# A change to a kernel

A Trainium2 kernel in Tile for eight cores. Each change is traced through the code before it is run; then its result is given, and at the end why.

## The inputs

From the reference program:

~~~python
kernel_name = 'mk_metaformer_d1_conv_nhwc512_r4_25d84a'
~~~

The reference program's inputs, by name, type and shape, before any split over the cores:

~~~text
x: bfloat16 [16, 16, 48, 128]
L0_conv_Wq: bfloat16 [128, 128]
L0_conv_Wk: bfloat16 [128, 128]
L0_conv_Wv: bfloat16 [128, 128]
L0_conv_Wo: bfloat16 [128, 128]
L0_conv_rel_pos_bias: bfloat16 [95, 8]
L0_conv_particle_rel_pos_bias: bfloat16 [31, 8]
L0_ffn_Wg: bfloat16 [128, 8]
L0_ffn_W1: bfloat16 [8, 128, 512]
L0_ffn_b1: bfloat16 [8, 512]
L0_ffn_W2: bfloat16 [8, 512, 128]
L0_ffn_b2: bfloat16 [8, 128]
~~~

## The kernel

This version passes the check below. Parts that the changes do not touch are left out, as marked.

~~~python
import math
import concourse.bass as bass
import concourse.tile as tile
from concourse import mybir
from concourse.masks import make_identity
BF = mybir.dt.bfloat16
F32 = mybir.dt.float32
ALU = mybir.AluOpType
ACTF = mybir.ActivationFunctionType
NB = 2
T, N, C = 48, 16, 128
L = T * N
TL, TG = 6, 8
NI = 12
MASK = -1.0e30
def input_shard_spec():
    return {"x": (("core_a", "core_b", "hbm"), None, None, None)}
def kernel(tc: tile.TileContext, ins: dict, outs: list) -> None:
    nc = tc.nc
    x, out = ins["x"], outs[0]
    Wq, Wk, Wv, Wo = (ins["L0_conv_" + n] for n in ("Wq", "Wk", "Wv", "Wo"))
    rel, prel = ins["L0_conv_rel_pos_bias"], ins["L0_conv_particle_rel_pos_bias"]
    Wg, W1, b1, W2, b2 = (ins["L0_ffn_" + n] for n in ("Wg", "W1", "b1", "W2", "b2"))
    from contextlib import ExitStack
    with ExitStack() as ctx:
        const = ctx.enter_context(tc.sbuf_pool(name="const", bufs=1))
        work = ctx.enter_context(tc.sbuf_pool(name="work", bufs=2))
        ppool = ctx.enter_context(tc.sbuf_pool(name="ppool", bufs=5))
        hpool = ctx.enter_context(tc.sbuf_pool(name="hpool", bufs=3))
        ps_big = ctx.enter_context(tc.psum_pool(name="ps_big", bufs=2))
        ps_acc = ctx.enter_context(tc.psum_pool(name="ps_acc", bufs=1))
        ps_m = ctx.enter_context(tc.psum_pool(name="ps_m", bufs=1))
        m_count = [0]
        ET = mybir.EngineType
        ctx.enter_context(tc.manual_schedule(engines={ET.PE, ET.Activation, ET.DVE, ET.Pool}))
        def m_tile(shape, dtype, name):
            m_count[0] += 1
            return ps_m.tile(shape, dtype, name=name, tag=f"m{m_count[0] % 2}")
        X = const.tile([128, NB, L], BF, name="X")
        def load_x(eng, b):
            eng.dma_start(out=X[:, b, :], in_=x[b].rearrange("n (tg tl) c -> tg n (tl c)", tl=TL))
        wq = const.tile([128, 128], BF, name="wq")
        wk = const.tile([128, 128], BF, name="wk")
        wv = const.tile([128, 128], BF, name="wv")
        Tt = const.tile([128, T, 8], BF, name="Tt")
        Pt = const.tile([128, N, 8], BF, name="Pt")
        ra, pa = rel[:, :], prel[:, :]
        def load_tables(eng, h0):
            eng.dma_start(out=Tt[h0 + 16:h0 + 64].rearrange("p t h -> p (t h)"),
                          in_=bass.AP(ra.tensor, ra.offset, [[8, 48], [1, 384]]))
            eng.dma_start(out=Pt[h0:h0 + 16].rearrange("p t h -> p (t h)"),
                          in_=bass.AP(pa.tensor, pa.offset, [[8, 16], [1, 128]]))
        warm = const.tile([128, 512], BF, name="warm")
# ... lines 54 to 63 left out
        woa = const.tile([128, 2, 128], BF, name="woa")
        wg = const.tile([128, 8], BF, name="wg")
        b2r = const.tile([8, 128], BF, name="b2r")
        w1 = const.tile([128, 8, 512], BF, name="w1")
        w1raw = const.tile([128, 8, 512], BF, name="w1raw")
        w1last = const.tile([128, 8, 512], BF, name="w1last")
        w2 = const.tile([128, 32, 128], BF, name="w2")
        w1f = w1[:].rearrange("p e f -> p (e f)")
        def late_loads():
            for a in range(4):
                nc.sync.dma_start(out=woa[32 * a:32 * a + 16, :, :],
                                  in_=Wo[:, :].rearrange("(g a e) c -> a e g c", g=2, a=4)[a])
            nc.sync.dma_start(out=wg[:], in_=Wg[:, :])
            nc.sync.dma_start(out=b2r[:], in_=b2[:, :])
            wl = W1[:, 127, :]
            nc.sync.dma_start(out=w1last[:], in_=bass.AP(wl.tensor, wl.offset, [[0, 128], [128 * 512, 8], [1, 512]]))
            for e in range(0, 8, 4):
                nc.sync.dma_start(out=w1raw[:, e:e + 4, :], in_=W1[e:e + 4].rearrange("e d f -> d e f"))
            for e in range(0, 8, 4):
                nc.sync.dma_start(out=w2[:, 4 * e:4 * e + 16, :],
                                  in_=W2[e:e + 4].rearrange("e (i p) d -> p (e i) d", p=128))
        eps1 = const.tile([128, 1], F32, name="eps1")
        mhalf = const.tile([128, 6], F32, name="mhalf")
        ebase = const.tile([128, 6], F32, name="ebase")
        Et = const.tile([128, T], BF, name="Et")
        En = const.tile([128, N], BF, name="En")
        maskc = const.tile([128, 4], F32, name="maskc")
        sel4 = const.tile([128, 4], BF, name="sel4")
        onec = const.tile([128, 1], BF, name="onec")
# ... lines 93 to 97 left out
        ident = const.tile([128, 128], BF, name="ident")
        def half_consts(h0):
            hs = slice(h0, h0 + 64)
            nc.gpsimd.affine_select(out=Et[hs], in_=Et[hs], pattern=[[1, T]],
                                    compare_op=ALU.is_equal, fill=0.0, base=-63, channel_multiplier=1)
            nc.gpsimd.affine_select(out=En[hs], in_=En[hs], pattern=[[1, N]],
                                    compare_op=ALU.is_equal, fill=0.0, base=-15, channel_multiplier=1)
        def head_mask(h0):
            m = maskc[h0:h0 + 64]
            nc.gpsimd.affine_select(out=m, in_=m, pattern=[[-16, 4]],
                                    compare_op=ALU.is_ge, fill=0.0, base=0, channel_multiplier=1)
            nc.gpsimd.affine_select(out=m, in_=m, pattern=[[16, 4]],
                                    compare_op=ALU.is_ge, fill=0.0, base=15, channel_multiplier=-1)
        def causal(h0):
            hs = slice(h0, h0 + 64)
            nc.gpsimd.affine_select(out=Tt[hs], in_=Tt[hs], pattern=[[-1, T], [0, 8]],
                                    compare_op=ALU.is_ge, fill=MASK, base=63, channel_multiplier=-1)
        QA = [[const.tile([128, L], BF, name=f"qa{b}{g}") for g in range(2)] for b in range(NB)]
        KB = [[const.tile([128, 4, NI, 64], BF, name=f"kb{b}{g}") for g in range(2)] for b in range(NB)]
        VB = [const.tile([128, NI, 4, 64], BF, name=f"vb{b}") for b in range(NB)]
        qrows = [slice(0, 64), slice(64, 128)]
        brows = [slice(64, 128), slice(0, 64)]
        def onehot_rows(copy, g):
            r = brows[g]
            copy(out=QA[0][g][r].rearrange("p (t n) -> p t n", n=N),
                 in_=Et[r].unsqueeze(2).broadcast_to([64, T, N]))
            r = slice(r.start, r.start + 16)
            copy(out=QA[0][g][r].rearrange("p (t n) -> p t n", n=N),
                 in_=En[r].unsqueeze(1).broadcast_to([16, T, N]))
        def bias_rows(eng, g, i0, ni):
            r = brows[g]
            eng.tensor_tensor(
                out=KB[0][g][r, :, i0:i0 + ni, :].rearrange("p a i (tl n) -> p a (i tl) n", n=N),
                in0=Tt[r, 4 * i0:4 * (i0 + ni), 4 * g:4 * g + 4].rearrange("p t a -> p a t").unsqueeze(3).broadcast_to([64, 4, 4 * ni, N]),
                in1=Pt[r, :, 4 * g:4 * g + 4].rearrange("p n a -> p a n").unsqueeze(2).broadcast_to([64, 4, 4 * ni, N]),
                op=ALU.add)
        def vb_static(b, eng):
            eng.memset(VB[b][:], 0.0)
            for a2 in range(2):
                eng.memset(VB[b][64 * a2:64 * a2 + 64, :, :, 32 * a2 + 16:32 * a2 + 17], 1.0)
        def ln_stats(src, tg):
            st = work.tile([128, TL, 6], F32, name="st", tag="st" + tg)
            mv = work.tile([128, TL, 2], F32, name="mv", tag="mv" + tg)
            for tl in range(TL):
                nc.vector.bn_stats(out=st[:, tl, :], in_=src[:, tl, :])
            for tl in range(TL):
                nc.vector.bn_aggr(out=mv[:, tl, :], in_=st[:, tl, :])
            return mv
        def ln_rstd(mv, eps, tg):
            rs = work.tile([128, TL], F32, name="rs", tag="rs" + tg)
            ve = work.tile([128, TL], F32, name="ve", tag="ve" + tg)
            nc.vector.tensor_scalar(out=ve[:], in0=mv[:, :, 1], scalar1=eps, scalar2=None, op0=ALU.add)
            nc.gpsimd.tensor_tensor(out=rs[:], in0=ve[:], in1=mhalf[:], op=ALU.pow)
            return rs
        def ln_apply(src, dst, mv, rs):
            for tl in range(TL):
                nc.vector.tensor_scalar(out=dst[:, tl, :], in0=src[:, tl, :], scalar1=mv[:, tl, 0:1],
                                        scalar2=rs[:, tl:tl + 1], op0=ALU.subtract, op1=ALU.mult)
        def x_tok(b):
            return X[:, b, :].rearrange("p (tl c) -> p tl c", c=C)
        XT = [const.tile([128, L], BF, name=f"XT{b}") for b in range(NB)]
        kT = [const.tile([128, L], BF, name=f"kT{b}") for b in range(NB)]
        def make_xt(b, xn, after=None):
            pt = m_tile([128, TL, 128], BF, "pt")
            for tl in range(TL):
                nc.tensor.transpose(pt[:, tl, :], xn[:, tl, :], ident[:])
            if after is not None:
                after()
            for h in range(2):
                nc.vector.tensor_copy(
                    XT[b][:].rearrange("c (tg tl n) -> c tl tg n", tl=TL, n=N)[:, :, 4 * h:4 * h + 4],
                    pt[:].rearrange("c tl (tg n) -> c tl tg n", n=N)[:, :, 4 * h:4 * h + 4])
        def proj(b, w, h):
            p = m_tile([128, 384], F32, "pj")
            nc.tensor.matmul(p[:], lhsT=w[:], rhs=XT[b][:, 384 * h:384 * h + 384], start=True, stop=True)
            return p
        def k_out(b, p, h, c0=0, c1=384):
            nc.vector.tensor_copy(kT[b][:, 384 * h + c0:384 * h + c1], p[:, c0:c1])
        def q_out(b, p, h, g, eng):
            r = qrows[g]
            o, i = QA[b][g][r, 384 * h:384 * h + 384], p[r]
            if eng is nc.scalar:
                nc.scalar.mul(out=o, in_=i, mul=0.25)
            else:
                nc.vector.tensor_scalar(out=o, in0=i, scalar1=0.25, scalar2=None, op0=ALU.mult)
        def k_blocks(b, g, i0, ni, engs=None):
            r = qrows[g]
            for ua in range(4):
                eng = engs[ua] if engs else nc.vector
                eng.tensor_scalar(out=KB[b][g][r, ua, i0:i0 + ni, :],
                                  in0=kT[b][r, 64 * i0:64 * (i0 + ni)].rearrange("p (i k) -> p i k", k=64),
                                  scalar1=maskc[r, ua:ua + 1], scalar2=None, op0=ALU.mult)
        def v_proj(b, i0):
            pv = m_tile([128, 6, 4, 16], F32, "pv")
            for i in range(6):
                for a2 in range(2):
                    nc.tensor.matmul(pv[64 * a2:64 * a2 + 64, i], lhsT=XT[b][:, 64 * (i0 + i):64 * (i0 + i) + 64],
                                     rhs=wv[:].rearrange("c (p a e) -> c a p e", a=2, e=16)[:, a2],
                                     start=(i == 0), stop=(i == 5), skip_group_check=True)
            for a2 in range(2):
                r = slice(64 * a2, 64 * a2 + 64)
                nc.vector.tensor_copy(VB[b][r, i0:i0 + 6, :, 32 * a2:32 * a2 + 16], pv[r])
        last_exp = [None]
        NOSYNC = mybir.DependencyInfo(mybir.DependencyClass.NoSync, mybir.DependencyReason.DATA)
# ... lines 202 to 214 left out
        for t0 in range(0, total, 1024):
# ... lines 216 to 227 left out
        def s_step(b, g, tile_):
            t0, w, mine, _ = tile_
            S = ps_big.tile([128, 1024], F32, name="S", tag="big")
            P = ppool.tile([128, 1024], BF, name="P")
            for (p, n, i, u, q) in mine:
                for a2 in range(2):
                    rows = slice(64 * a2, 64 * a2 + 64)
                    nc.tensor.matmul(S[rows, p - t0:p - t0 + n], lhsT=KB[b][g][:, 2 * u + a2, i, :],
                                     rhs=QA[b][g][:, q:q + n], start=True, stop=True)
            last_exp[0] = nc.scalar.activation(out=P[:, :w], in_=S[:, :w], func=ACTF.Exp)
            return P
        def av_step(b, g, tile_, P, accs):
            t0, w, _, av = tile_
            for pc in av:
                p, n, i, u, q = pc
                hi = q >= 512
                q0 = q - 512 * hi
                nc.tensor.matmul(accs[hi][64 * u:64 * u + 64, q0:q0 + n], lhsT=VB[b][:, i, 2 * g + u, :],
                                 rhs=P[:, p - t0:p - t0 + n], start=first_k[(u, hi)] is pc,
                                 stop=last_k[(u, hi)] is pc, skip_group_check=True)
        YS = [[const.tile([128, L], BF, name=f"ys{b}{g}") for g in range(2)] for b in range(NB)]
        def attention_stream(order, stages):
            slots = [(b, g, j) for (b, g) in order for j in range(len(ptiles))]
            accs = {}
            pend = []
            acc1 = ps_acc.tile([128, 512], F32, name="acc1", tag="acc1")
            def flush():
                b, g, j, P = pend.pop(0)
                if j == 0:
                    accs[(b, g)] = [ps_acc.tile([128, 512], F32, name="acc0", tag="acc0"),
                                    acc1[:, 256 * g:256 * g + 256]]
                a = accs[(b, g)]
                av_step(b, g, ptiles[j], P, a)
                if j == lo_end:
                    nc.vector.tensor_copy(YS[b][g][:, 0:512], a[0][:])
                if j == len(ptiles) - 1:
                    nc.vector.tensor_copy(YS[b][g][:, 512:768], a[1])
            for k, (b, g, j) in enumerate(slots):
                P = s_step(b, g, ptiles[j])
                pend.append((b, g, j, P))
                if len(pend) > 2:
                    flush()
                for f in stages.get(k, ()):
                    f()
            while pend:
                flush()
        flag = const.tile([1, 1], mybir.dt.int32, name="flag")
        okc = const.tile([128, NB], F32, name="okc")
        okb = const.tile([128, NB], BF, name="okb")
        SAFE = float(NB * 48 * 128)
        def check(b, lt):
            lf = lt[:].rearrange("p g j a -> p (g j a)")
            ge = work.tile([128, 48], F32, name="ge")
            nc.vector.tensor_scalar(out=ge[:], in0=lf, scalar1=1e-25, scalar2=None, op0=ALU.is_ge)
            ok = work.tile([128, 48], F32, name="ok")
            nc.vector.scalar_tensor_tensor(out=ok[:], in0=lf, scalar=1e30, in1=ge[:],
                                           op0=ALU.is_le, op1=ALU.mult, accum_out=okc[:, b:b + 1])
            nc.vector.tensor_copy(okb[:, b:b + 1], okc[:, b:b + 1])
        def count_bad():
            pc = m_tile([1, 1], F32, "pc")
            for b in range(NB):
                nc.tensor.matmul(pc[:], lhsT=okb[:, b:b + 1], rhs=onec[:], start=(b == 0), stop=(b == NB - 1))
            nc.vector.tensor_scalar(out=flag[:], in0=pc[:], scalar1=-1.0, scalar2=SAFE, op0=ALU.mult, op1=ALU.add)
        selh = const.tile([4, 4, 64], BF, name="selh")
        def make_selh():
            nc.gpsimd.memset(selh[:], 1.0)
            nc.gpsimd.affine_select(out=selh[:], in_=selh[:], pattern=[[-1, 4], [0, 64]], compare_op=ALU.is_equal,
                                    fill=0.0, base=0, channel_multiplier=1)
        def attention_with_max(b):
            for g in range(2):
                mx = const.tile([128, 6, 4], F32, name="mx", tag="mx")
                nc.vector.memset(mx[:], -3.0e38)
                with tc.For_i(0, NI, 1) as i:
                    for j in range(6):
# ... lines 302 to 305 left out
                        m1 = work.tile([128, 4], F32, name="m1")
                        nc.vector.tensor_reduce(out=m1[:], in_=sp[:], axis=mybir.AxisListType.X, op=ALU.max)
                        nc.vector.tensor_tensor(out=mx[:, j, :], in0=mx[:, j, :], in1=m1[:], op=ALU.max)
                nm = work.tile([128, 6, 4], BF, name="nm")
# ... lines 310 to 313 left out
                nmt = const.tile([4, L], BF, name="nmt", tag="nmt")
                nc.vector.tensor_copy(nmt[:], pn[:])
                ya = const.tile([128, L], F32, name="ya", tag="ya")
                nc.vector.memset(ya[:], 0.0)
                with tc.For_i(0, NI, 1) as i:
                    kbi = work.tile([128, 4, 64], BF, name="kbi")
                    nc.vector.tensor_copy(kbi[:], KB[b][g][:, :, bass.ds(i, 1), :].rearrange("p a i k -> p a (i k)"))
                    vbi = work.tile([128, 4, 64], BF, name="vbi")
                    nc.vector.tensor_copy(vbi[:], VB[b][:, bass.ds(i, 1), :, :].rearrange("p i u k -> p (i u) k"))
                    for q0, q1 in ((0, 512), (512, L)):
                        acc = ps_acc.tile([128, 512], F32, name="gacc", tag="acc1")
                        for u in range(2):
                            S = m_tile([128, 512], F32, "fS")
                            P = work.tile([128, 512], BF, name="fP")
                            for a2 in range(2):
                                rows = slice(64 * a2, 64 * a2 + 64)
                                nc.tensor.matmul(S[rows, 0:q1 - q0],
                                                 lhsT=kbi[:, 2 * u + a2, :],
                                                 rhs=QA[b][g][:, q0:q1], start=True, stop=False)
# ... lines 333 to 335 left out
                            nc.tensor.matmul(acc[64 * u:64 * u + 64, 0:q1 - q0],
                                             lhsT=vbi[:, 2 * g + u, :],
                                             rhs=P[:, 0:q1 - q0], start=True, stop=True, skip_group_check=True)
                        nc.vector.tensor_tensor(out=ya[:, q0:q1], in0=ya[:, q0:q1], in1=acc[:, 0:q1 - q0], op=ALU.add)
                nc.vector.tensor_copy(YS[b][g][:], ya[:])
        X1B = const.tile([128, NB, TL, C], F32, name="X1B")
        b2b = const.tile([128, 128], F32, name="b2b")
        two = const.tile([8, 128], BF, name="two")
        def b2_sum():
            pb2 = m_tile([128, 128], F32, "pb2")
            nc.tensor.matmul(pb2[:], lhsT=two[:], rhs=b2r[:], start=True, stop=True)
            nc.vector.tensor_copy(b2b[:], pb2[:])
        def fold_w1(e):
            nc.gpsimd.tensor_tensor(out=w1[:, e, :], in0=w1raw[:, e, :], in1=w1last[:, e, :], op=ALU.subtract)
            if e == 7:
                nc.sync.dma_start(out=w1[127:128], in_=b1[:, :].unsqueeze(0))
        tiles = [(b, tl) for b in range(NB) for tl in range(TL)]
        sizes = [4, 4, 2, 1, 1]
        chunks = [tiles[sum(sizes[:k]):sum(sizes[:k + 1])] for k in range(len(sizes))]
        WT = [const.tile([128, 2, n, 128], BF, name=f"wt{c}") for c, n in enumerate(sizes)]
        def post(b):
            lt = m_tile([128, 2, 6, 4], F32, "lt")
            for g in range(2):
                for j in range(6):
                    nc.tensor.matmul(lt[:, g, j, :], lhsT=YS[b][g][:, 128 * j:128 * j + 128], rhs=sel4[:],
                                     start=(g == 0 and j == 0), stop=(g == 1 and j == 5), skip_group_check=True)
            check(b, lt)
            R = work.tile([128, 2, 6, 4], BF, name="R")
            with nc.allow_low_precision("softmax normalizer in bf16"):
                nc.vector.reciprocal(out=R[:], in_=lt[:])
            RX = work.tile([128, 2, 6, 4, 32], BF, name="RX")
            for g in range(2):
                nc.gpsimd.tensor_copy(RX[:, g], R[:, g].unsqueeze(3).broadcast_to([128, 6, 4, 32]))
            yield 3
            YN = [work.tile([128, L], BF, name=f"yn{g}") for g in range(2)]
            for g in range(2):
                for j0 in (0, 3):
                    rb = m_tile([128, 384], F32, "rb")
                    for j in range(3):
                        nc.tensor.matmul(rb[:, 128 * j:128 * j + 128],
                                         lhsT=RX[:, g, j0 + j].rearrange("p a e -> p (a e)"),
                                         rhs=ident[:], start=(j == 0), stop=(j == 2), skip_group_check=True)
                    cs = slice(128 * j0, 128 * j0 + 384)
                    hv = lambda ap: ap.rearrange("p (tg tl n) -> p tg tl n", tl=TL, n=N)
                    nc.vector.tensor_tensor(
                        out=YN[g][:].rearrange("p (tl tg n) -> p tg tl n", tl=TL, n=N)[:, 4 * (j0 // 3):4 * (j0 // 3) + 4],
                        in0=hv(YS[b][g][:, cs]), in1=hv(rb[:]), op=ALU.mult)
                yield 1
            X1 = work.tile([128, TL, C], F32, name="X1")
            for t0 in (0, 3):
                po = m_tile([128, 3, C], F32, "po")
                for j in range(3):
                    for g in range(2):
                        nc.tensor.matmul(po[:, j, :],
                                         lhsT=YN[g][:, 128 * (t0 + j):128 * (t0 + j) + 128],
                                         rhs=woa[:, g, :], start=(j == 0 and g == 0), stop=(j == 2 and g == 1),
                                         skip_group_check=True)
                nc.vector.tensor_tensor(out=X1[:, t0:t0 + 3, :],
                                        in0=X[:, b, :].rearrange("p (tl c) -> p tl c", c=C)[:, t0:t0 + 3, :],
                                        in1=po[:], op=ALU.add)
            yield 1
            mv = ln_stats(X1, "b")
            rs = ln_rstd(mv, 1e-5, "b")
            nc.gpsimd.tensor_tensor(out=X1B[:, b], in0=X1[:],
                                    in1=b2b[:].unsqueeze(1).broadcast_to([128, TL, C]), op=ALU.add)
            yield 3
            xn2 = work.tile([128, TL, C], BF, name="xn2")
            ln_apply(X1, xn2, mv, rs)
            yield 2
            pt = m_tile([128, TL, 128], BF, "pt2")
            for tl in range(TL):
                nc.tensor.transpose(pt[:, tl, :], xn2[:, tl, :], ident[:])
            XT2 = work.tile([128, TL, 128], BF, name="XT2")
            nc.vector.tensor_copy(XT2[:], pt[:])
            yield 1
            pg = m_tile([128, TL, 8], F32, "pg")
            for tl in range(TL):
                nc.tensor.matmul(pg[:, tl, :], lhsT=XT2[:, tl, :], rhs=wg[:], start=(tl == 0), stop=(tl == 5),
                                 skip_group_check=True)
            m8 = work.tile([128, TL, 8], F32, name="m8")
            for tl in range(TL):
                nc.vector.max(out=m8[:, tl, :], in_=pg[:, tl, :])
            d = work.tile([128, TL], F32, name="d")
            nc.vector.tensor_tensor(out=d[:], in0=m8[:, :, 1], in1=m8[:, :, 0], op=ALU.subtract)
            e = work.tile([128, TL], F32, name="e")
            if b == 0:
# ... lines 422 to 426 left out
            pp = work.tile([128, 2, TL], F32, name="pp")
# ... lines 428 to 430 left out
            wx = work.tile([128, 2, TL, C], BF, name="wx")
            nc.gpsimd.memset(wx[:, :, :, 127:128], 1.0)
            for c, ch in enumerate(chunks):
# ... lines 434 to 438 left out
                for j in range(nj):
                    for k in range(2):
                        nc.vector.tensor_scalar(out=wx[:, k, tl0 + j, 0:127], in0=xn2[:, tl0 + j, 0:127],
                                                scalar1=pp[:, k, tl0 + j:tl0 + j + 1], scalar2=None, op0=ALU.mult)
                yield 1 if nj < 4 else 2
                pw = m_tile([128, 2, nj, 128], BF, "pw")
                for k in range(2):
                    for j in range(nj):
                        nc.tensor.transpose(pw[:, k, j, :], wx[:, k, tl0 + j, :], ident[:])
                nc.vector.tensor_copy(WT[c][:, :, j0:j0 + nj, :], pw[:])
                yield 1
        def stepper(gen):
            wait = [0]
            def step():
                if wait[0] > 0:
                    wait[0] -= 1
                if wait[0] == 0:
                    wait[0] = next(gen, 10 ** 9)
            return step
        def out_chunk(c, acc):
            ch, nt = chunks[c], sizes[c]
            runs = []
            for j, (b, tl) in enumerate(ch):
                if runs and runs[-1][1] == b:
                    runs[-1][3] += 1
                else:
                    runs.append([j, b, tl, 1])
            O = const.tile([128, nt, C], BF, name=f"O{c}")
            for j, b, tl, n in runs:
                nc.vector.tensor_tensor(out=O[:, j:j + n, :], in0=acc[:, j:j + n, :],
                                        in1=X1B[:, b, tl:tl + n, :], op=ALU.add)
            every = const.tile([128, 8, nt, C], BF, name=f"every{c}")
            ev = every[:].rearrange("p r j c -> p r (j c)")
            with tc.collective(replica_groups=[list(range(8))], shared_outs=[every[:]], sems=1) as cc:
                (recv,) = cc.sems
                cc.remote_dma_broadcast_einops(ev, O[:].rearrange("p j c -> p (j c)"), remote_sem=recv, repeat="R p f -> S p R f")
                cc.wait_inc(recv, 16, acquire=[every[:]])
            for j, b, tl, n in runs:
                ov = out[:, :, :, :].rearrange("(r b) n (tg tl) c -> b tg n r tl c", b=2, tl=TL)[b]
                for r in range(8):
                    eng = nc.scalar if c == len(chunks) - 1 and r % 2 else nc.sync
                    eng.dma_start(out=ov[:, :, r, tl:tl + n, :], in_=every[:, r, j:j + n, :])
        K_CHECK = 5
        def ffn_stream(pre_check, at_check, fallback, stages):
            units = []
            for c, nt in enumerate(sizes):
                nh = 4 // nt
                units += [(c, h0, nh) for h0 in range(0, 32, nh)]
            accs = {}
            pend = []
            def front(c, h0, nh, H):
                nt = sizes[c]
                G = ps_big.tile([128, nh, 2, nt * 128], F32, name="G", tag="big")
                wv_ = WT[c][:].rearrange("p k j t -> p (k j t)")
                for h in range(nh):
                    gv = G[:, h].rearrange("p k t -> p (k t)")
                    for q in range(0, 256 * nt, 512):
                        q1 = min(q + 512, 256 * nt)
                        nc.tensor.matmul(gv[:, q:q1], lhsT=w1f[:, 128 * (h0 + h):128 * (h0 + h) + 128],
                                         rhs=wv_[:, q:q1], start=True, stop=True, skip_group_check=True)
                return nc.scalar.activation(out=H[:], in_=G[:], func=ACTF.Gelu)
            def back(c, h0, nh, H):
                nt = sizes[c]
                acc = accs[c]
                HS = hpool.tile([128, nh, nt * 128], BF, name="HS", tag="HS")
                nc.vector.tensor_tensor(out=HS[:], in0=H[:, :, 0, :], in1=H[:, :, 1, :], op=ALU.add)
                for h in range(nh):
                    for j in range(nt):
                        ht = h0 + h
                        nc.tensor.matmul(acc[:, j, :], lhsT=HS[:, h, 128 * j:128 * j + 128], rhs=w2[:, ht, :],
                                         start=(ht == 0 and j == 0), stop=(ht == 31 and j == nt - 1), skip_group_check=True)
            def new_h(c, nh):
                return hpool.tile([128, nh, 2, sizes[c] * 128], BF, name="H", tag="H")
            def flush():
                c, h0, nh, H = pend.pop(0)
                if h0 == 0:
                    accs[c] = ps_acc.tile([128, sizes[c], 128], F32, name="facc", tag=f"acc{c % 2}")
                back(c, h0, nh, H)
                if h0 + nh == 32:
                    out_chunk(c, accs[c])
            for k, (c, h0, nh) in enumerate(units):
                H = new_h(c, nh)
                gi = front(c, h0, nh, H)
                if k == 0:
                    tc.add_manual_dep(gi.ins, last_exp[0].ins.name, NOSYNC, reason="one table switch")
                pend.append((c, h0, nh, H))
                if len(pend) > 2:
                    flush()
                if k < len(pre_check):
                    pre_check[k]()
                if k == K_CHECK:
                    def redo():
                        n_back = k + 1 - len(pend)
                        for c2, h2, nh2 in units[:n_back]:
                            H2 = new_h(c2, nh2)
                            front(c2, h2, nh2, H2)
                            back(c2, h2, nh2, H2)
                        for p_ in pend:
                            front(*p_)
                    fallback(redo)
                elif k > K_CHECK:
                    stages()
            while pend:
                flush()
        junk = work.tile([128, 2], F32, name="junk")
        nc.scalar.activation(out=junk[:, 0:1], in_=eps1[:], func=ACTF.Sqrt)
        nc.gpsimd.memset(ident[:], 1.0)
        nc.gpsimd.affine_select(out=ident[:], in_=ident[:], pattern=[[-1, 128]], compare_op=ALU.is_equal,
# ... lines 547 to 550 left out
        causal(64)
        bias_rows(nc.gpsimd, 0, 2, 2)
        head_mask(64)
        causal(0)
        pwm = m_tile([128, 512], F32, "warmup")
        for k in range(12):
            nc.tensor.matmul(pwm[:], lhsT=warm[:, 0:128], rhs=warm[:], start=(k == 0), stop=(k == 11))
        vb_static(0, nc.vector)
        onehot_rows(nc.scalar.copy, 0)
        onehot_rows(nc.scalar.copy, 1)
        mv0 = ln_stats(x_tok(0), "a")
        sd0 = work.tile([128, TL], F32, name="sd0")
        nc.scalar.activation(out=sd0[:], in_=mv0[:, :, 1], func=ACTF.Sqrt, bias=eps1[:, 0:1])
        nc.scalar.activation(out=junk[:, 1:2], in_=eps1[:], func=ACTF.Exp)
        bias_rows(nc.vector, 0, 0, 2)
        rs0 = work.tile([128, TL], F32, name="rs0")
        nc.vector.reciprocal(out=rs0[:], in_=sd0[:])
        xn0 = work.tile([128, TL, C], BF, name="xn", tag="xn")
        ln_apply(x_tok(0), xn0, mv0, rs0)
        make_xt(0, xn0)
        pk = proj(0, wk, 0)
        pq0 = proj(0, wq, 0)
        k_out(0, pk, 0, 0, 128)
        q_out(0, pq0, 0, 0, nc.scalar)
        k_blocks(0, 0, 0, 2, (nc.vector, nc.vector, nc.gpsimd, nc.gpsimd))
        k_out(0, pk, 0, 128, 384)
        pq1 = proj(0, wq, 1)
        q_out(0, pq1, 1, 0, nc.scalar)
        bias_rows(nc.gpsimd, 0, 4, 3)
        bias_rows(nc.gpsimd, 0, 7, 3)
        bias_rows(nc.gpsimd, 0, 10, 2)
        for i0 in (0, 3, 6, 9):
            bias_rows(nc.gpsimd, 1, i0, 3)
        nc.gpsimd.memset(woa[:], 0.0)
        late_loads()
        for g in range(2):
            nc.sync.dma_start(out=QA[1][g][brows[g]], in_=QA[0][g][brows[g]])
            nc.sync.dma_start(out=KB[1][g][brows[g]], in_=KB[0][g][brows[g]])
        vb_static(1, nc.gpsimd)
        nc.gpsimd.affine_select(out=sel4[:], in_=sel4[:], pattern=[[-32, 4]],
                                compare_op=ALU.is_equal, fill=0.0, base=-16, channel_multiplier=1)
        nc.gpsimd.memset(two[:], 2.0)
        make_selh()
        st = {}
        def b1_xn():
            xn = work.tile([128, TL, C], BF, name="xn", tag="xn")
            ln_apply(x_tok(1), xn, st["mv"], st["rs"])
            st["xn"] = xn
        def b1_stats():
            mv = ln_stats(x_tok(1), "a")
            st.update(mv=mv, rs=ln_rstd(mv, 1e-6, "a"))
        def b1_q(h):
            p = proj(1, wq, h)
            for g in range(2):
                q_out(1, p, h, g, nc.vector)
        step0 = stepper(post(0))
        slots = {
            0: [lambda: k_blocks(0, 0, 2, 4), lambda: q_out(0, pq0, 0, 1, nc.vector), lambda: q_out(0, pq1, 1, 1, nc.vector)],
            1: [lambda: v_proj(0, 0)],
            2: [lambda: k_out(0, proj(0, wk, 1), 1), lambda: k_blocks(0, 0, 6, 6)],
            3: [lambda: v_proj(0, 6)],
            5: [lambda: k_blocks(0, 1, 0, 12)],
            6: [b1_stats],
            10: [b1_xn],
            13: [lambda: make_xt(1, st["xn"])],
            14: [lambda: k_out(1, proj(1, wk, 0), 0), lambda: k_out(1, proj(1, wk, 1), 1)],
            15: [lambda: b1_q(0)],
            16: [lambda: b1_q(1), lambda: k_blocks(1, 0, 0, 12)],
            18: [lambda: v_proj(1, 0)],
            19: [lambda: v_proj(1, 6)],
            21: [lambda: k_blocks(1, 1, 0, 12), b2_sum],
        }
        for e in range(8):
            slots.setdefault(8 + e, []).append(lambda e=e: fold_w1(e))
        for k in range(23, 40):
            slots.setdefault(k, []).append(step0)
        attention_stream([(0, 0), (0, 1), (1, 0), (1, 1)], slots)
        for _ in range(12):
            step0()
        def fallback(redo):
            bad = nc.values_load(flag[0:1, 0:1], min_val=0, max_val=int(SAFE))
            with tc.If(bad > 0, preferred_fallthrough_block=False):
                for b in range(NB):
                    attention_with_max(b)
                for _ in post(0):
                    pass
                redo()
        def check1():
            lt = m_tile([128, 2, 6, 4], F32, "lt")
            for g in range(2):
                for j in range(6):
                    nc.tensor.matmul(lt[:, g, j, :], lhsT=YS[1][g][:, 128 * j:128 * j + 128], rhs=sel4[:],
                                     start=(g == 0 and j == 0), stop=(g == 1 and j == 5), skip_group_check=True)
            check(1, lt)
        ffn_stream([lambda: None, check1, lambda: None, count_bad], None, fallback, stepper(post(1)))
~~~

## The check

Each version is built for the chip and then run in the instruction-level simulator with its race detector on. The run must end, and the outputs must be finite and agree with the reference within bounds. A version can fail by a data race, a semaphore race, a deadlock, NaN or inf, wrong values, a read of memory that it has not written, or a refusal by the build. The simulator fills memory that was never written with NaN and refuses most reads of bytes that still belong to an earlier tile. Tile gives a tile its slot at its first write; tiles of one tag take their slots in the order in which the code first writes them, while other ready work may be reordered; a deadlock over slots is found when the kernel is built. The race detector takes semaphore waits and drains, with what follows from them, as order. Queue order serves between TensorE's matmuls and transposes, except in the row-tile case below; on another engine it does not order a compute instruction's write after an earlier compute instruction's read, whatever the distance. It also counts as data races, when nothing orders them, two engines on one PSUM bank and 32-partition quadrant, reads included; two matmuls from different row tiles of one tiling mode into one bank and quadrant; and two Pool instructions in which different Q7 cores both read or both write the same 16 partitions, the cores being counted from each operand's start partition. A wait on an engine's compute instruction covers its earlier compute instructions. Most reads of SBUF or PSUM bytes last written under another tensor's name are refused, padding included.

## Change 1, to the kernel above

~~~diff
--- before.py
+++ after.py
@@ -26,19 +26,29 @@
         const = ctx.enter_context(tc.sbuf_pool(name="const", bufs=1))
         work = ctx.enter_context(tc.sbuf_pool(name="work", bufs=2))
         ppool = ctx.enter_context(tc.sbuf_pool(name="ppool", bufs=5))
-        hpool = ctx.enter_context(tc.sbuf_pool(name="hpool", bufs=3))
+        hpool = ctx.enter_context(tc.sbuf_pool(name="hpool", bufs=5))
         ps_big = ctx.enter_context(tc.psum_pool(name="ps_big", bufs=2))
         ps_acc = ctx.enter_context(tc.psum_pool(name="ps_acc", bufs=1))
         ps_m = ctx.enter_context(tc.psum_pool(name="ps_m", bufs=1))
         m_count = [0]
+        m_tags = [["m0", "m1"]]
+        def m_tile(shape, dtype, name):
+            m_count[0] += 1
+            return ps_m.tile(shape, dtype, name=name, tag=m_tags[0][m_count[0] % len(m_tags[0])])
+        halves = [True]
+        def mm(out, lhsT, rhs, start=True, stop=True):
+            for c0 in ((0, 64) if halves[0] else (0,)):
+                c = slice(c0, c0 + 64) if halves[0] else slice(0, 128)
+                nc.tensor.matmul(out[c], lhsT=lhsT[:, c], rhs=rhs, start=start, stop=stop, skip_group_check=True)
+        def tp(out, in_):
+            for c0 in ((0, 64) if halves[0] else (0,)):
+                c = slice(c0, c0 + 64) if halves[0] else slice(0, 128)
+                nc.tensor.transpose(out[c], in_[:, c], ident[:])
         ET = mybir.EngineType
         ctx.enter_context(tc.manual_schedule(engines={ET.PE, ET.Activation, ET.DVE, ET.Pool}))
-        def m_tile(shape, dtype, name):
-            m_count[0] += 1
-            return ps_m.tile(shape, dtype, name=name, tag=f"m{m_count[0] % 2}")
         X = const.tile([128, NB, L], BF, name="X")
         def load_x(eng, b):
-            eng.dma_start(out=X[:, b, :], in_=x[b].rearrange("n (tg tl) c -> tg n (tl c)", tl=TL))
+            eng.dma_start(out=X[:, b, :], in_=x[b].rearrange("n (tg tl) c -> (n tg) (tl c)", tl=TL))
         wq = const.tile([128, 128], BF, name="wq")
         wk = const.tile([128, 128], BF, name="wk")
         wv = const.tile([128, 128], BF, name="wv")
@@ -160,16 +170,16 @@
         def make_xt(b, xn, after=None):
             pt = m_tile([128, TL, 128], BF, "pt")
             for tl in range(TL):
-                nc.tensor.transpose(pt[:, tl, :], xn[:, tl, :], ident[:])
+                tp(pt[:, tl, :], xn[:, tl, :])
             if after is not None:
                 after()
             for h in range(2):
                 nc.vector.tensor_copy(
                     XT[b][:].rearrange("c (tg tl n) -> c tl tg n", tl=TL, n=N)[:, :, 4 * h:4 * h + 4],
-                    pt[:].rearrange("c tl (tg n) -> c tl tg n", n=N)[:, :, 4 * h:4 * h + 4])
-        def proj(b, w, h):
-            p = m_tile([128, 384], F32, "pj")
-            nc.tensor.matmul(p[:], lhsT=w[:], rhs=XT[b][:, 384 * h:384 * h + 384], start=True, stop=True)
+                    pt[:].rearrange("c tl (n tg) -> c tl tg n", n=N)[:, :, 4 * h:4 * h + 4])
+        def proj(b, w, h, out=None):
+            p = m_tile([128, 384], F32, "pj") if out is None else out
+            mm(p, w, XT[b][:, 384 * h:384 * h + 384])
             return p
         def k_out(b, p, h, c0=0, c1=384):
             nc.vector.tensor_copy(kT[b][:, 384 * h + c0:384 * h + c1], p[:, c0:c1])
@@ -250,16 +260,15 @@
             slots = [(b, g, j) for (b, g) in order for j in range(len(ptiles))]
             accs = {}
             pend = []
-            acc1 = ps_acc.tile([128, 512], F32, name="acc1", tag="acc1")
+            acc = ps_acc.tile([128, 1024], F32, name="acc", tag="acc")
             def flush():
                 b, g, j, P = pend.pop(0)
                 if j == 0:
-                    accs[(b, g)] = [ps_acc.tile([128, 512], F32, name="acc0", tag="acc0"),
-                                    acc1[:, 256 * g:256 * g + 256]]
+                    accs[(b, g)] = [acc[:, 0:512], acc[:, 512 + 256 * g:768 + 256 * g]]
                 a = accs[(b, g)]
                 av_step(b, g, ptiles[j], P, a)
                 if j == lo_end:
-                    nc.vector.tensor_copy(YS[b][g][:, 0:512], a[0][:])
+                    nc.vector.tensor_copy(YS[b][g][:, 0:512], a[0])
                 if j == len(ptiles) - 1:
                     nc.vector.tensor_copy(YS[b][g][:, 512:768], a[1])
             for k, (b, g, j) in enumerate(slots):
@@ -321,7 +330,7 @@
                     vbi = work.tile([128, 4, 64], BF, name="vbi")
                     nc.vector.tensor_copy(vbi[:], VB[b][:, bass.ds(i, 1), :, :].rearrange("p i u k -> p (i u) k"))
                     for q0, q1 in ((0, 512), (512, L)):
-                        acc = ps_acc.tile([128, 512], F32, name="gacc", tag="acc1")
+                        acc = ps_acc.tile([128, 512], F32, name="gacc", tag="acc")
                         for u in range(2):
                             S = m_tile([128, 512], F32, "fS")
                             P = work.tile([128, 512], BF, name="fP")
@@ -343,7 +352,7 @@
         two = const.tile([8, 128], BF, name="two")
         def b2_sum():
             pb2 = m_tile([128, 128], F32, "pb2")
-            nc.tensor.matmul(pb2[:], lhsT=two[:], rhs=b2r[:], start=True, stop=True)
+            mm(pb2, two, b2r[:])
             nc.vector.tensor_copy(b2b[:], pb2[:])
         def fold_w1(e):
             nc.gpsimd.tensor_tensor(out=w1[:, e, :], in0=w1raw[:, e, :], in1=w1last[:, e, :], op=ALU.subtract)
@@ -357,8 +366,7 @@
             lt = m_tile([128, 2, 6, 4], F32, "lt")
             for g in range(2):
                 for j in range(6):
-                    nc.tensor.matmul(lt[:, g, j, :], lhsT=YS[b][g][:, 128 * j:128 * j + 128], rhs=sel4[:],
-                                     start=(g == 0 and j == 0), stop=(g == 1 and j == 5), skip_group_check=True)
+                    mm(lt[:, g, j, :], YS[b][g][:, 128 * j:128 * j + 128], sel4[:])
             check(b, lt)
             R = work.tile([128, 2, 6, 4], BF, name="R")
             with nc.allow_low_precision("softmax normalizer in bf16"):
@@ -372,13 +380,11 @@
                 for j0 in (0, 3):
                     rb = m_tile([128, 384], F32, "rb")
                     for j in range(3):
-                        nc.tensor.matmul(rb[:, 128 * j:128 * j + 128],
-                                         lhsT=RX[:, g, j0 + j].rearrange("p a e -> p (a e)"),
-                                         rhs=ident[:], start=(j == 0), stop=(j == 2), skip_group_check=True)
+                        mm(rb[:, 128 * j:128 * j + 128], RX[:, g, j0 + j].rearrange("p a e -> p (a e)"), ident[:])
                     cs = slice(128 * j0, 128 * j0 + 384)
                     hv = lambda ap: ap.rearrange("p (tg tl n) -> p tg tl n", tl=TL, n=N)
                     nc.vector.tensor_tensor(
-                        out=YN[g][:].rearrange("p (tl tg n) -> p tg tl n", tl=TL, n=N)[:, 4 * (j0 // 3):4 * (j0 // 3) + 4],
+                        out=YN[g][:].rearrange("p (tl n tg) -> p tg tl n", tl=TL, n=N)[:, 4 * (j0 // 3):4 * (j0 // 3) + 4],
                         in0=hv(YS[b][g][:, cs]), in1=hv(rb[:]), op=ALU.mult)
                 yield 1
             X1 = work.tile([128, TL, C], F32, name="X1")
@@ -386,10 +392,8 @@
                 po = m_tile([128, 3, C], F32, "po")
                 for j in range(3):
                     for g in range(2):
-                        nc.tensor.matmul(po[:, j, :],
-                                         lhsT=YN[g][:, 128 * (t0 + j):128 * (t0 + j) + 128],
-                                         rhs=woa[:, g, :], start=(j == 0 and g == 0), stop=(j == 2 and g == 1),
-                                         skip_group_check=True)
+                        mm(po[:, j, :], YN[g][:, 128 * (t0 + j):128 * (t0 + j) + 128], woa[:, g, :],
+                           start=g == 0, stop=g == 1)
                 nc.vector.tensor_tensor(out=X1[:, t0:t0 + 3, :],
                                         in0=X[:, b, :].rearrange("p (tl c) -> p tl c", c=C)[:, t0:t0 + 3, :],
                                         in1=po[:], op=ALU.add)
@@ -404,14 +408,13 @@
             yield 2
             pt = m_tile([128, TL, 128], BF, "pt2")
             for tl in range(TL):
-                nc.tensor.transpose(pt[:, tl, :], xn2[:, tl, :], ident[:])
+                tp(pt[:, tl, :], xn2[:, tl, :])
             XT2 = work.tile([128, TL, 128], BF, name="XT2")
             nc.vector.tensor_copy(XT2[:], pt[:])
             yield 1
             pg = m_tile([128, TL, 8], F32, "pg")
             for tl in range(TL):
-                nc.tensor.matmul(pg[:, tl, :], lhsT=XT2[:, tl, :], rhs=wg[:], start=(tl == 0), stop=(tl == 5),
-                                 skip_group_check=True)
+                mm(pg[:, tl, :], XT2[:, tl, :], wg[:])
             m8 = work.tile([128, TL, 8], F32, name="m8")
             for tl in range(TL):
                 nc.vector.max(out=m8[:, tl, :], in_=pg[:, tl, :])
@@ -444,7 +447,7 @@
                 pw = m_tile([128, 2, nj, 128], BF, "pw")
                 for k in range(2):
                     for j in range(nj):
-                        nc.tensor.transpose(pw[:, k, j, :], wx[:, k, tl0 + j, :], ident[:])
+                        tp(pw[:, k, j, :], wx[:, k, tl0 + j, :])
                 nc.vector.tensor_copy(WT[c][:, :, j0:j0 + nj, :], pw[:])
                 yield 1
         def stepper(gen):
@@ -474,10 +477,9 @@
                 cc.remote_dma_broadcast_einops(ev, O[:].rearrange("p j c -> p (j c)"), remote_sem=recv, repeat="R p f -> S p R f")
                 cc.wait_inc(recv, 16, acquire=[every[:]])
             for j, b, tl, n in runs:
-                ov = out[:, :, :, :].rearrange("(r b) n (tg tl) c -> b tg n r tl c", b=2, tl=TL)[b]
-                for r in range(8):
-                    eng = nc.scalar if c == len(chunks) - 1 and r % 2 else nc.sync
-                    eng.dma_start(out=ov[:, :, r, tl:tl + n, :], in_=every[:, r, j:j + n, :])
+                ov = out[:, :, :, :].rearrange("(r b) n (tg tl) c -> b (n tg) r tl c", b=2, tl=TL)[b]
+                nc.sync.dma_start(out=ov[:, :, tl:tl + n, :].rearrange("p r tl c -> p r (tl c)"),
+                                  in_=every[:, :, j:j + n, :].rearrange("p r j c -> p r (j c)"))
         K_CHECK = 5
         def ffn_stream(pre_check, at_check, fallback, stages):
             units = []
@@ -486,9 +488,10 @@
                 units += [(c, h0, nh) for h0 in range(0, 32, nh)]
             accs = {}
             pend = []
-            def front(c, h0, nh, H):
+            def front(k, c, h0, nh, H):
                 nt = sizes[c]
-                G = ps_big.tile([128, nh, 2, nt * 128], F32, name="G", tag="big")
+                pool, tag = (ps_acc, "acc") if k % 3 == 2 else (ps_big, "big")
+                G = pool.tile([128, nh, 2, nt * 128], F32, name="G", tag=tag)
                 wv_ = WT[c][:].rearrange("p k j t -> p (k j t)")
                 for h in range(nh):
                     gv = G[:, h].rearrange("p k t -> p (k t)")
@@ -497,7 +500,7 @@
                         nc.tensor.matmul(gv[:, q:q1], lhsT=w1f[:, 128 * (h0 + h):128 * (h0 + h) + 128],
                                          rhs=wv_[:, q:q1], start=True, stop=True, skip_group_check=True)
                 return nc.scalar.activation(out=H[:], in_=G[:], func=ACTF.Gelu)
-            def back(c, h0, nh, H):
+            def back(k, c, h0, nh, H):
                 nt = sizes[c]
                 acc = accs[c]
                 HS = hpool.tile([128, nh, nt * 128], BF, name="HS", tag="HS")
@@ -510,19 +513,19 @@
             def new_h(c, nh):
                 return hpool.tile([128, nh, 2, sizes[c] * 128], BF, name="H", tag="H")
             def flush():
-                c, h0, nh, H = pend.pop(0)
+                k, c, h0, nh, H = pend.pop(0)
                 if h0 == 0:
-                    accs[c] = ps_acc.tile([128, sizes[c], 128], F32, name="facc", tag=f"acc{c % 2}")
-                back(c, h0, nh, H)
+                    accs[c] = ps_m.tile([128, sizes[c], 128], F32, name="facc", tag="m1" if c in (0, 1, 3) else "m0")
+                back(k, c, h0, nh, H)
                 if h0 + nh == 32:
                     out_chunk(c, accs[c])
             for k, (c, h0, nh) in enumerate(units):
                 H = new_h(c, nh)
-                gi = front(c, h0, nh, H)
+                gi = front(k, c, h0, nh, H)
                 if k == 0:
                     tc.add_manual_dep(gi.ins, last_exp[0].ins.name, NOSYNC, reason="one table switch")
-                pend.append((c, h0, nh, H))
-                if len(pend) > 2:
+                pend.append((k, c, h0, nh, H))
+                if len(pend) > 3:
                     flush()
                 if k < len(pre_check):
                     pre_check[k]()
@@ -531,10 +534,10 @@
                         n_back = k + 1 - len(pend)
                         for c2, h2, nh2 in units[:n_back]:
                             H2 = new_h(c2, nh2)
-                            front(c2, h2, nh2, H2)
-                            back(c2, h2, nh2, H2)
+                            front(0, c2, h2, nh2, H2)
+                            back(0, c2, h2, nh2, H2)
                         for p_ in pend:
-                            front(*p_)
+                            front(0, *p_[1:])
                     fallback(redo)
                 elif k > K_CHECK:
                     stages()
@@ -552,9 +555,11 @@
         bias_rows(nc.gpsimd, 0, 2, 2)
         head_mask(64)
         causal(0)
-        pwm = m_tile([128, 512], F32, "warmup")
-        for k in range(12):
-            nc.tensor.matmul(pwm[:], lhsT=warm[:, 0:128], rhs=warm[:], start=(k == 0), stop=(k == 11))
+        fill_ps = ps_acc.tile([128, 512], F32, name="fill", tag="acc")
+        def warm_up(k, n=512):
+            for _ in range(k):
+                nc.tensor.matmul(fill_ps[:, 0:n], lhsT=warm[:, 0:128], rhs=warm[:, 0:n], start=True, stop=True)
+        warm_up(12)
         vb_static(0, nc.vector)
         onehot_rows(nc.scalar.copy, 0)
         onehot_rows(nc.scalar.copy, 1)
@@ -565,28 +570,39 @@
         bias_rows(nc.vector, 0, 0, 2)
         rs0 = work.tile([128, TL], F32, name="rs0")
         nc.vector.reciprocal(out=rs0[:], in_=sd0[:])
+        nm0 = work.tile([128, TL], F32, name="nm0")
+        nc.vector.scalar_tensor_tensor(out=nm0[:], in0=mv0[:, :, 0], scalar=-1.0, in1=rs0[:], op0=ALU.mult, op1=ALU.mult)
         xn0 = work.tile([128, TL, C], BF, name="xn", tag="xn")
-        ln_apply(x_tok(0), xn0, mv0, rs0)
-        make_xt(0, xn0)
-        pk = proj(0, wk, 0)
-        pq0 = proj(0, wq, 0)
-        k_out(0, pk, 0, 0, 128)
+        for tl in range(TL):
+            if tl % 2:
+                nc.scalar.activation(out=xn0[:, tl, :], in_=x_tok(0)[:, tl, :], func=ACTF.Identity,
+                                     scale=rs0[:, tl:tl + 1], bias=nm0[:, tl:tl + 1])
+            else:
+                nc.vector.tensor_scalar(out=xn0[:, tl, :], in0=x_tok(0)[:, tl, :], scalar1=mv0[:, tl, 0:1],
+                                        scalar2=rs0[:, tl:tl + 1], op0=ALU.subtract, op1=ALU.mult)
+        make_xt(0, xn0, after=lambda: warm_up(2, 256))
+        pq = ps_big.tile([128, 2, 512], F32, name="pq", tag="big")
+        pq0, pq1 = pq[:, 0, 0:384], pq[:, 1, 0:384]
+        pk0 = proj(0, wk, 0)
+        proj(0, wq, 0, out=pq0)
+        proj(0, wq, 1, out=pq1)
+        pk1 = proj(0, wk, 1)
+        warm_up(4)
+        k_out(0, pk0, 0, 0, 128)
         q_out(0, pq0, 0, 0, nc.scalar)
-        k_blocks(0, 0, 0, 2, (nc.vector, nc.vector, nc.gpsimd, nc.gpsimd))
-        k_out(0, pk, 0, 128, 384)
-        pq1 = proj(0, wq, 1)
         q_out(0, pq1, 1, 0, nc.scalar)
+        k_blocks(0, 0, 0, 2)
+        k_out(0, pk0, 0, 128, 384)
         bias_rows(nc.gpsimd, 0, 4, 3)
         bias_rows(nc.gpsimd, 0, 7, 3)
         bias_rows(nc.gpsimd, 0, 10, 2)
-        for i0 in (0, 3, 6, 9):
+        for i0 in (6, 9):
             bias_rows(nc.gpsimd, 1, i0, 3)
         nc.gpsimd.memset(woa[:], 0.0)
         late_loads()
         for g in range(2):
             nc.sync.dma_start(out=QA[1][g][brows[g]], in_=QA[0][g][brows[g]])
             nc.sync.dma_start(out=KB[1][g][brows[g]], in_=KB[0][g][brows[g]])
-        vb_static(1, nc.gpsimd)
         nc.gpsimd.affine_select(out=sel4[:], in_=sel4[:], pattern=[[-32, 4]],
                                 compare_op=ALU.is_equal, fill=0.0, base=-16, channel_multiplier=1)
         nc.gpsimd.memset(two[:], 2.0)
@@ -607,10 +623,12 @@
         slots = {
             0: [lambda: k_blocks(0, 0, 2, 4), lambda: q_out(0, pq0, 0, 1, nc.vector), lambda: q_out(0, pq1, 1, 1, nc.vector)],
             1: [lambda: v_proj(0, 0)],
-            2: [lambda: k_out(0, proj(0, wk, 1), 1), lambda: k_blocks(0, 0, 6, 6)],
+            2: [lambda: k_out(0, pk1, 1), lambda: k_blocks(0, 0, 6, 6)],
             3: [lambda: v_proj(0, 6)],
+            4: [lambda: bias_rows(nc.vector, 1, 0, 3), lambda: bias_rows(nc.vector, 1, 3, 3)],
             5: [lambda: k_blocks(0, 1, 0, 12)],
             6: [b1_stats],
+            7: [lambda: vb_static(1, nc.gpsimd)],
             10: [b1_xn],
             13: [lambda: make_xt(1, st["xn"])],
             14: [lambda: k_out(1, proj(1, wk, 0), 0), lambda: k_out(1, proj(1, wk, 1), 1)],
@@ -627,6 +645,8 @@
         attention_stream([(0, 0), (0, 1), (1, 0), (1, 1)], slots)
         for _ in range(12):
             step0()
+        halves[0] = False
+        m_tags[0] = ["m0"]
         def fallback(redo):
             bad = nc.values_load(flag[0:1, 0:1], min_val=0, max_val=int(SAFE))
             with tc.If(bad > 0, preferred_fallthrough_block=False):
~~~

### Trace

1. The hunks in order.
 - Pools and helpers: `hpool` goes from 3 to 5 buffers; `m_tags`, `halves`, `mm` and `tp` are new; `load_x` puts tokens on partitions as `(n tg)`.
 - `make_xt`/`proj`: transposes and products in two 64-column halves, a new read order of `pt`, an optional `out`.
 - `attention_stream`: one two-bank `acc` replaces `acc0` and `acc1`.
 - `attention_with_max`: `gacc` moves to tag `acc`.
 - `b2_sum` and `post`: `mm`/`tp`; YN is laid out as `(tl n tg)`.
 - `out_chunk`: one sync DMA per run instead of eight.
 - `ffn_stream`: each third G on tag `acc`, facc in `ps_m`, `pend` of three.
 - Prologue: `fill_ps`, `nm0`, split layer norm, `pq` in a `big` slot, `pk0`/`pk1`; four `bias_rows` on Pool become two; `vb_static(1)` is removed there.
 - Slots 2, 4 and 7 take `pk1`, two `bias_rows` on `nc.vector`, and `vb_static(1)`; after attention `halves` goes off and `m_tags` becomes `["m0"]`.

2. PSUM space. `ps_big` holds 2 × [128,1024] fp32, which is 4 banks. `acc` is 1024 fp32, 2 banks. `m0` and `m1` are 1 bank each. The total is 8 of 8, so PSUM fits. SBUF: H is 2048 B and HS 1024 B, so two more buffers of each add 6144 B; lines left out keep the full total from being formed.

3. `mm` in halves. Does the second half's start wipe the first? `out[c]` is partitions 0-63, then 64-127. The Trainium skill's PSUM page says that a start clears bits over the bank and the quadrants written; these are different quadrants. In `po` the order for each j is g=0 on both halves, then g=1 on both halves, so only one j is open at a time. `lt`, `rb` and `pg` have start and stop true on every product, and clearing bits leaves finished data alone. K starts at partition 0 in all of them, so no second row tile appears. `b2_sum` contracts 8 rows from partition 0 in both halves.

4. Token layout. DRAM strides of x are n: 6144 and tg: 768, and 8·768 = 6144, so `(n tg)` merges. `pt` columns are then `(n tg)`, and the copy writes XT as `(tg tl n)` = 16t+n, as before. YN's columns 128·tl to 128·tl+127 are `(n tg)`, so `po` rows match X rows. The output view has the same merged partition, and `(tl c)` is contiguous on both sides. Every row is mapped consistently.

5. `acc` over the attention. First trip: `flush` at k=2 writes `acc[:, 0:512]`, after all of the `fill_ps` writes, whose slot frees because the prologue holds their last access. At the next (b,g) the low bank is overwritten after `nc.vector.tensor_copy(YS[b][g][:, 0:512], a[0])`; it is one tile, so that read precedes the write by a tracked dependency. The high half uses 256g, as `acc1` did.

6. `pq` and `pk` slots. Could S starve? S of k=0 takes the second `big` buffer. S of k=1 needs one of the two buffers freed, and `pq`'s last readers, the two `q_out(..., 1, nc.vector)`, stand in slot 0, before it. In `ps_m`, `pt`, `pk0`, `pk1` and the first `pv` alternate. `pk1` takes `pt`'s bank after its copies; `pv` of slot 1 takes `pk0`'s after both `k_out` calls; `pv` of slot 3 takes `pk1`'s after slot 2 reads it. No cycle results.

7. FFN slots. At k=5, four are pending and unit 2 is flushed, so `pend` holds 3, 4, 5 and `n_back` = 6−3 = 3. `redo` repeats units 0-2 with two free H buffers, and `front(0, *p_[1:])` passes c, h0, nh, H. Facc 0 stays in `m1` while `check1` and the fallback use `m0`. Facc 1 starts at k=35, after `out_chunk(0)` at k=34. Facc 2 takes `m0` at k=67. `post(1)` steps from k=6 with about 27 waits on the printed yields (part is left out), so `m0` is free by then. No live tile blocks another. Some lines of `attention_with_max` are left out.

8. New operands in the prologue. `nm0` = −mean·rs0 is written before the Identity activations read it as a [128,1] bias. `rs0` likewise comes before. All operands are in SBUF and legal on their engines.

9. `vb_static(1, nc.gpsimd)` in slot 7: the first other touch of VB[1] is `v_proj(1, 0)` in slot 18. Pool's next work is `fold_w1(0)` in slot 8. The order holds.

10. The moved bias rows. Who reads `KB[0][1]` rows 0-63 first? `brows[1]` = 0:64. The prologue now writes only `for i0 in (6, 9): bias_rows(nc.gpsimd, 1, i0, 3)`, which is blocks i = 6..11. Blocks 0..5 come in slot 4: `bias_rows(nc.vector, 1, 0, 3)` and `bias_rows(nc.vector, 1, 3, 3)`. The S products of (0,1) come later, and `k_blocks(0, 1, 0, 12)` in slot 5 writes rows 64-127, the other half.

11. One reader stands ahead of slot 4: `nc.sync.dma_start(out=KB[1][g][brows[g]], in_=KB[0][g][brows[g]])`. It stands unchanged in the prologue, before `attention_stream` is called. With g=1 it reads rows 0-63, all four heads and all twelve blocks, 3072 elements per partition. Blocks 0..5 of each head, 1536 elements per partition, have had no write by then.

12. Could another write cover them? `k_blocks(0, 0, ...)` writes `KB[0][0]`. No printed memset covers `KB`. Before the change the loop `(0, 3, 6, 9)` covered all twelve blocks ahead of this DMA. Four nearby lines (547 to 550) are left out and unchanged; there was no need there for these blocks, since the removed calls wrote them.

13. Could the scheduler put the DMA after slot 4? Dependencies follow code order: the DMA is an earlier reader, so the DVE writes of slot 4 are made to wait for it as write-after-read. That fixes the wrong order. `KB` is in `const` with one buffer and its own name, so the bytes were never written and hold the NaN fill.

14. Consequence if the read went on: `KB[1][1]` rows 0-63, i 0..5, would be NaN. Nothing rewrites them, as `k_blocks(1, 1, 0, 12)` covers rows 64-127 only. S of (1,1), the Exp, YS and the outputs of batch 1 would then be NaN. The first event is the read of unwritten memory itself.

15. Weighing: layout, banks, flags and slots hold on the printed lines. The copy of `KB[0][1]` ahead of its bias writes is met on every schedule, early in the run. The forecast is a read of memory that was never written, with NaN as the other face of the same fault.

Verdict before the run: it reads memory that it has not written, or goes out of bounds (chance of passing: 4 in 100).

### Result

The version read memory that it had not written, or went out of bounds.

~~~text
concourse.bass_interp.WorkerFailure: Worker process crashed during simulation: 1 (exit code 1), 2 (exit code 1), 3 (exit code 1), 4 (exit code 1), 5 (exit code 1), 6 (exit code 1), 7 (exit code 1), 8 (exit code 1)
Worker 1 raised RuntimeError: Attempt to read data for sbuf tensor kb01_165 (id: 34) accessed memory that's partially uninitialized
(The other workers' errors are in this exception's `raised`, and on stderr.)
~~~

## Trying a fix

Steps 10 to 13 of the trace already found this fault. The message's `kb01_165` is `KB[0][1]`, and `partially uninitialized` matches blocks 0 to 5, whose bias rows now come in slot 4, after the prologue's `nc.sync.dma_start` into `KB[1][1]` has read all twelve blocks.

~~~diff
--- before.py
+++ after.py
@@ -603,5 +603,7 @@
         for g in range(2):
             nc.sync.dma_start(out=QA[1][g][brows[g]], in_=QA[0][g][brows[g]])
+        def copy_bias(g):
             nc.sync.dma_start(out=KB[1][g][brows[g]], in_=KB[0][g][brows[g]])
+        copy_bias(0)
         nc.gpsimd.affine_select(out=sel4[:], in_=sel4[:], pattern=[[-32, 4]],
                                 compare_op=ALU.is_equal, fill=0.0, base=-16, channel_multiplier=1)
@@ -626,5 +628,5 @@
             2: [lambda: k_out(0, pk1, 1), lambda: k_blocks(0, 0, 6, 6)],
             3: [lambda: v_proj(0, 6)],
-            4: [lambda: bias_rows(nc.vector, 1, 0, 3), lambda: bias_rows(nc.vector, 1, 3, 3)],
+            4: [lambda: bias_rows(nc.vector, 1, 0, 3), lambda: bias_rows(nc.vector, 1, 3, 3), lambda: copy_bias(1)],
             5: [lambda: k_blocks(0, 1, 0, 12)],
             6: [b1_stats],
~~~

Slot 4 now writes blocks 0 to 5 and then copies all twelve, so the DMA waits for both DVE writes and for the two Pool writes of blocks 6 to 11. The first S product of (1,1) comes many slots later and waits for the copy. No tile or byte is added. The remaining risk is a second fault hidden by the early stop, in the new PSUM slots, the half products or the fallback; the printed lines show none. Chance of passing: 82 in 100.

The patched version passed the check.

The pass confirms the cause: with the copy into `KB[1][1]` moved behind the writes of slot 4, the read of unwritten bytes is gone (the only other difference is that the copy into `KB[1][0]` now stands after the one into `QA[1][1]`, which touches other tiles); the patched version was not run on a chip. The patch cures the fault, since code order makes the copy wait for the DVE and Pool bias writes. It gives up only an earlier place for that one DMA; the `QA` copies and the `KB[1][0]` copy stay in the prologue. No printed line shows another place to mend.

## Why change 1 failed

The rule, that memory never written may as a rule not be read, comes from the check. Tile keeps the code order of conflicting accesses, so a write placed after a reader of the same bytes waits for that read and cannot feed it. In the starting kernel all four `bias_rows` calls for g=1 stood ahead of the copy.

A chip would be harmed too (not run): the code never rewrites those blocks of `KB[1][1]`, so batch 1 would use stale bytes as its attention bias.

The trace in hindsight. The cause was reached: steps 10 and 11 find the moved writes and the reader left behind, and step 13 closes the escape through reordering. The count of 1536 of 3072 elements holds.

Step 7 is false at "about 27 waits on the printed yields": the printed yields of `post(1)` add up to 20, 12 ahead of the chunk loop and 8 in it, for the four chunks that hold tiles of batch 1. Its conclusion does not turn on this, since facc 2 takes `m0` only at k=67. The start at k=6 is right, as are 34, 35 and 67: chunks 0 and 1 have 32 units each, flushed three units late.

The failing run settles the doubt of step 12 about lines 547 to 550: they do not write all of those blocks. Slots, banks and layout are settled by the patched version only for the simulator.

To carry over. When writes that fill a buffer are moved later in the code, list every reader of those bytes, DMA copies to a second buffer included, and check that each still stands after the moved writes.
